# Conditioned linear attention, multi-timescale gating and quantised gated feed-forward block

A Trainium2 kernel in Tile, and a series of changes to it. Each change is traced through the code, then its result is given.

Each of the B batches passes through `attention`, `cond2` and `ffn`; the 512-column banks fix T at 512 and C at 256, so `NT` is 4 and `KC` is 2. TensorE writes matmuls and transposes into PSUM: five one-bank `ps` slots, one two-bank `pe` slot and one `po` bank. ScalarE and VectorE empty those banks into SBUF tiles of the pools `cp`, `p1` and `p2`, GpSimd does some elementwise work, and `load_input` fetches the next batch on the sync queue. `attention` and `ffn` are generators, and `in_turns` alternates the code of `ffn(b)` and `attention(b + 1)` at their `yield` lines. The framework derives all semaphores from tile accesses, and a tile reuses a slot only after every access to the slot's earlier tile.

## The inputs

The reference program's inputs, by name, type and shape:

~~~text
x: float32 [8, 512, 256]
itok_B_0_7: int32 [8]
condB_tauraws: float32 [8]
cond_256: float32 [8, 64]
condB_bn2: float32 [8]
cond_1024: float32 [8, 256]
L0_cond_weight: float32 [8, 256, 256]
L0_cond_bias: float32 [8, 256]
L0_attn_Wq: float32 [256, 256]
L0_attn_Wk: float32 [256, 256]
L0_attn_Wv: float32 [256, 256]
L0_attn_Wo: float32 [256, 256]
L0_attn_G1: float32 [256, 16]
L0_attn_G2: float32 [16, 256]
L0_attn_gamma: float32 [256]
L0_attn_beta: float32 [256]
L0_attn_theta: float32 [16, 1, 16]
L0_cond2_tau_ctx: float32 []
L0_cond2_Wg: float32 [256, 512]
L0_cond2_bg: float32 [256]
L0_cond2_Wn1: float32 [64, 256]
L0_cond2_bn1: float32 [64]
L0_cond2_Wsoma: float32 [256, 256]
L0_cond2_bsoma: float32 [256]
L0_cond2_Wtemp: float32 [256, 256]
L0_cond2_btemp: float32 [256]
L0_cond2_Wout: float32 [256, 256]
L0_cond2_gamma: float32 [256]
L0_cond2_beta: float32 [256]
L0_ffn_w_gate: float32 [1024, 256]
L0_ffn_w_up: float32 [1024, 256]
L0_ffn_w_down: float32 [256, 1024]
~~~

## The kernel

This version passes the check below.

~~~python
from contextlib import ExitStack
import concourse.bass as bass
import concourse.tile as tile
from concourse import mybir
from concourse.masks import make_identity
from concourse._compat import with_exitstack
F32 = mybir.dt.float32
BF = mybir.dt.bfloat16
I32 = mybir.dt.int32
AF = mybir.ActivationFunctionType
ALU = mybir.AluOpType
AX = mybir.AxisListType
P = 128
EPS = 1e-5
MAGIC = 12582912.0
TWO_PI_1 = 6.28125
TWO_PI_2 = 0.001934051513671875
TWO_PI_3 = 1.2556659146e-06
INV_TWO_PI = 0.15915494309189535
HALF_PI = 1.5707963267948966
PI_BELOW = 3.1415925
@with_exitstack
def adaln_attn_ffn_kernel(ctx: ExitStack, tc: tile.TileContext, a: dict, out: bass.AP):
    nc = tc.nc
    x = a["x"]
    B, T, C = x.shape
    NT = T // P
    KC = C // P
    NS = a["weightT"].shape[0]
    H, HD = 16, 16
    NG = 4
    D = a["blend"].shape[0]
    HN = a["wn1T"].shape[1]
    INNER = a["w_gateT"].shape[1]
    KI = INNER // P
    cp = ctx.enter_context(tc.tile_pool(name="const", bufs=1))
    ps = ctx.enter_context(tc.tile_pool(name="ps", bufs=5, space=bass.MemoryType.PSUM))
    ps_e = ctx.enter_context(tc.tile_pool(name="ps_e", bufs=1, space=bass.MemoryType.PSUM))
    ps_o = ctx.enter_context(tc.tile_pool(name="ps_o", bufs=1, space=bass.MemoryType.PSUM))
    p1 = ctx.enter_context(tc.tile_pool(name="p1", bufs=1))
    p2 = ctx.enter_context(tc.tile_pool(name="p2", bufs=2))
    p3 = ctx.enter_context(tc.tile_pool(name="p3", bufs=3))
    def bank(name, dtype=F32):
        return ps.tile([P, 512 if dtype == F32 else 1024], dtype, tag="ps", name=name)
    ident = cp.tile([P, P], F32, name="ident")
    make_identity(nc, ident)
    ident_bf = cp.tile([P, P], BF, name="ident_bf")
    nc.vector.tensor_copy(ident_bf, ident)
    ones = cp.tile([P, P], F32, name="ones")
    nc.vector.memset(ones, 1.0)
    eps_col = cp.tile([P, 1], F32, name="eps_col")
    nc.vector.memset(eps_col, EPS)
    tri = cp.tile([P, P], F32, name="tri")
    nc.gpsimd.affine_select(
        out=tri, in_=ones, pattern=[[1, P]], compare_op=ALU.is_ge, fill=0.0, base=0, channel_multiplier=-1
    )
    bdmask = cp.tile([P, 4 * HD], F32, name="bdmask")
    nc.vector.memset(bdmask, 0.0)
    for j in range(4):
        nc.vector.memset(bdmask[32 * j : 32 * (j + 1), j * HD : (j + 1) * HD], 1.0)
    sid_t = cp.tile([1, B], I32, name="sid_t")
    nc.sync.dma_start(sid_t, a["sid"].rearrange("(o n) -> o n", o=1))
    def load_input(b):
        xs = p2.tile([P, NT, C], F32, tag="x", name=f"x_{b}")
        nc.sync.dma_start(xs, x[b].rearrange("(t p) c -> p t c", p=P))
        sid = nc.sync.value_load(sid_t[0:1, b : b + 1], min_val=0, max_val=NS - 1)
        wt = p2.tile([P, KC, C], F32, tag="wt", name=f"wt_{b}")
        nc.sync.dma_start(
            wt,
            a["weightT"].rearrange("s (k p) o -> s p k o", p=P)[bass.ds(sid, 1)].rearrange("s p k o -> (s p) k o"),
        )
        bt = p2.tile([P, KC], F32, tag="bt", name=f"bt_{b}")
        nc.sync.dma_start(bt, a["biasT"][bass.ds(sid, 1)].rearrange("s p k -> (s p) k"))
        return xs, wt, bt
    first_input = load_input(0)
    def load_w(name, src, pool=cp, tag=None, eng=nc.scalar):
        rows, cols = src.shape
        t = pool.tile([P, rows // P, cols], F32, tag=tag or name, name=name)
        eng.dma_start(t, src.rearrange("(k p) n -> p k n", p=P))
        return t
    def load_row(name, src):
        t = cp.tile([P, src.shape[0]], F32, name=name)
        nc.scalar.dma_start(t, src.partition_broadcast(P))
        return t
    theta_c = cp.tile([P, NG], F32, name="theta_c")
    nc.scalar.dma_start(theta_c, a["theta_c"])
    wdup = {}
    for n in ("wq", "wk"):
        raw = load_w(n + "_raw", a[n], p2, "gate")
        t = cp.tile([P, KC, H, 2, HD], F32, name=n + "_d")
        for e in range(2):
            nc.gpsimd.tensor_copy(t[:, :, :, e, :], raw.rearrange("p k (h d) -> p k h d", d=HD))
        wdup[n] = t.rearrange("p k h e d -> p k (h e d)")
    wv = load_w("wv", a["wv"])
    wo = load_w("wo", a["wo"])
    g1 = load_w("g1", a["g1"])
    g2 = cp.tile([HD, C], F32, name="g2")
    nc.scalar.dma_start(g2, a["g2"])
    gamma_a = load_row("gamma_a", a["gamma_a"])
    beta_a = load_row("beta_a", a["beta_a"])
    cs = cp.tile([P, NG, T], F32, name="cs")
    pos = p1.tile([P, T], F32, tag="h1", name="pos")
    nc.gpsimd.iota(pos, pattern=[[1, T]], base=0, channel_multiplier=0, allow_small_or_imprecise_dtypes=True)
    row_i = p1.tile([P, 1], I32, tag="row_i", name="row_i")
    nc.gpsimd.iota(row_i, pattern=[[0, 1]], base=0, channel_multiplier=1)
    nc.vector.tensor_scalar(row_i, row_i, 16, None, ALU.bitwise_and)
    is_cos = p1.tile([P, 1], F32, tag="is_cos", name="is_cos")
    nc.vector.tensor_scalar(is_cos, row_i, -1.0 / 16.0, 1.0, ALU.mult, ALU.add)
    quarter = p1.tile([P, 1], F32, tag="quarter", name="quarter")
    nc.vector.tensor_scalar(quarter, is_cos, 0.25, None, ALU.mult)
    half_pi = p1.tile([P, 1], F32, tag="half_pi", name="half_pi")
    nc.vector.tensor_scalar(half_pi, is_cos, HALF_PI, None, ALU.mult)
    for g in range(NG):
        ang = p2.tile([P, T], F32, tag="kT", name=f"ang_{g}")
        nc.vector.tensor_scalar(ang, pos, theta_c[:, g : g + 1], None, ALU.mult)
        turns = p2.tile([P, T], F32, tag="qT", name=f"turns_{g}")
        nc.vector.tensor_scalar(turns, ang, INV_TWO_PI, quarter, ALU.mult, ALU.add)
        nc.vector.tensor_scalar(turns, turns, MAGIC, -MAGIC, ALU.add, ALU.add)
        for part in (TWO_PI_1, TWO_PI_2, TWO_PI_3):
            nc.vector.scalar_tensor_tensor(ang, turns, -part, ang, ALU.mult, ALU.add)
        nc.vector.tensor_scalar(ang, ang, half_pi, PI_BELOW, ALU.add, ALU.min)
        nc.vector.tensor_scalar(ang, ang, -PI_BELOW, None, ALU.max)
        nc.scalar.activation(cs[:, g, :], ang, AF.Sin)
    vz_bufs = []
    for i in range(2):
        vz = cp.tile([P, NT, H // 2, 4, HD], F32, name=f"vz{i}")
        nc.gpsimd.memset(vz, 0.0)
        vz_bufs.append(vz)
    def chunk(t):
        return slice(t * P, (t + 1) * P)
    def layer_stats(src, mv_row):
        st = p3.tile([P, nc.vector.BN_STATS_DIM], F32, tag="bn", name="bn")
        nc.vector.bn_stats(st, src)
        nc.vector.bn_aggr(mv_row, st)
    def layer_rstd(mv, name):
        r = p2.tile([P, NT], F32, tag="rstd", name=name)
        nc.scalar.activation(r, mv[:, :, 1], AF.Sqrt, bias=eps_col)
        nc.vector.reciprocal(r, r)
        return r
    def attention(b, xs, wt, bt, done):
        xT = p1.tile([P, KC, T], F32, tag="xog", name=f"xT_{b}")
        for k in range(KC):
            pt = bank(f"pxT_{b}_{k}")
            for t in range(NT):
                nc.tensor.transpose(pt[:, chunk(t)], xs[:, t, chunk(k)], ident)
            nc.scalar.copy(xT[:, k, :], pt)
        yT = p1.tile([P, KC, T], F32, tag="yT", name=f"yT_{b}")
        for o in range(KC):
            py = bank(f"py_{b}_{o}")
            for k in range(KC):
                nc.tensor.matmul(py, wt[:, k, chunk(o)], xT[:, k, :], start=k == 0, stop=k == KC - 1)
            nc.scalar.activation(yT[:, o, :], py, AF.Identity, bias=bt[:, o : o + 1])
        nc.gpsimd.tensor_add(xs, xs, beta_a.unsqueeze(1).to_broadcast([P, NT, C]))
        vz = vz_bufs[b % 2]
        for t in range(0, NT, 2):
            pv = bank(f"pv_{b}_{t}").rearrange("p (t c) -> p t c", t=2)
            for u in range(2):
                for k in range(KC):
                    nc.tensor.matmul(
                        pv[:, u, :], yT[:, k, chunk(t + u)], wv[:, k, :], start=k == 0, stop=k == KC - 1
                    )
            for u in range(2):
                nc.scalar.copy(vz[:, t + u, :, 0:4:3, :], pv[:, u, :].rearrange("p (a e d) -> p a e d", e=2, d=HD))
        yield
        aT = p1.tile([P, KC, T], F32, tag="aT", name=f"aT_{b}")
        for g in range(NG):
            qk = []
            for n in ("wk", "wq"):
                pq = bank(f"p{n}_{b}_{g}")
                for k in range(KC):
                    nc.tensor.matmul(pq, wdup[n][:, k, chunk(g)], yT[:, k, :], start=k == 0, stop=k == KC - 1)
                sg = p2.tile([P, T], F32, tag="sg", name=f"sg{n}_{b}_{g}")
                nc.scalar.activation(sg, pq, AF.Sigmoid)
                nc.vector.tensor_mul(sg, pq, sg)
                dst = p2.tile([P, T], F32, tag=n[1] + "T", name=f"{n[1]}T_{b}_{g}")
                nc.gpsimd.tensor_mul(dst, sg, cs[:, g, :])
                qk.append(dst)
            kT, qT = qk
            pk = bank(f"pk_{b}_{g}")[:, : (NT - 1) * P]
            for c in range(NT - 1):
                nc.tensor.transpose(pk[:, chunk(c)], kT[:, chunk(c)], ident)
            kt = p2.tile([P, (NT - 1) * P], F32, tag="kt", name=f"kt_{b}_{g}")
            nc.scalar.copy(kt, pk)
            pst = bank(f"pst_{b}_{g}")[:, : (NT - 1) * 64].rearrange("p (c f) -> p c f", f=64)
            for c in range(NT - 1):
                nc.tensor.matmul(
                    pst[:, c, :], kt[:, chunk(c)], vz[:, c, 2 * g : 2 * g + 2, 0:4:3, :], start=True, stop=True
                )
            st = p2.tile([P, NT - 1, 64], F32, tag="st", name=f"st_{b}_{g}")
            nc.vector.tensor_mul(st, pst, bdmask.unsqueeze(1).to_broadcast([P, NT - 1, 64]))
            for c in range(1, NT - 1):
                nc.gpsimd.tensor_add(st[:, c, :], st[:, c, :], st[:, c - 1, :])
            if g % 2 == 0:
                po = ps_o.tile([P, T], F32, tag="po", name=f"po_{b}_{g}")
            for hh in range(2):
                pe = ps_e.tile([P, 2, T], F32, tag="pe", name=f"pe_{b}_{g}_{hh}")
                for c in range(NT):
                    for e in range(2):
                        r = slice(32 * (2 * hh + e), 32 * (2 * hh + e) + 32)
                        nc.tensor.matmul(pe[:, e, chunk(c)], kT[r, chunk(c)], qT[r, chunk(c)], start=True, stop=True)
                et = p2.tile([P, 2 * NT, P], F32, tag="et", name=f"et_{b}_{g}_{hh}")
                nc.vector.tensor_mul(
                    et,
                    pe.rearrange("p e (c n) -> p (e c) n", n=P),
                    tri.unsqueeze(1).to_broadcast([P, 2 * NT, P]),
                )
                q0 = 32 * (2 * (g % 2) + hh)
                for c in range(NT):
                    dst = po[q0 : q0 + 32, chunk(c)]
                    if c:
                        nc.tensor.matmul(
                            dst, st[:, c - 1, 32 * hh : 32 * hh + 32], qT[:, chunk(c)], start=True, stop=False
                        )
                    for e in range(2):
                        nc.tensor.matmul(
                            dst,
                            vz[:, c, 2 * g + hh, 2 * e : 2 * e + 2, :].rearrange("p e d -> p (e d)"),
                            et[:, e * NT + c, :],
                            start=c == 0 and e == 0,
                            stop=e == 1,
                        )
            if g % 2 == 1:
                nc.scalar.copy(aT[:, g // 2, :], po)
            yield
        pg = bank(f"pg_{b}")
        for k in range(KC):
            nc.tensor.matmul(pg[:HD, :], g1[:, k, :], yT[:, k, :], start=k == 0, stop=k == KC - 1)
        g1T = p1.tile([HD, T], F32, tag="g1T", name=f"g1T_{b}")
        nc.scalar.copy(g1T, pg[:HD, :])
        og = p1.tile([P, NT, C], F32, tag="xog", name=f"og_{b}")
        mv = p2.tile([P, NT, 2], F32, tag="mv", name=f"mv_{b}")
        for t in range(0, NT, 2):
            pgt = bank(f"pgt_{b}_{t}").rearrange("p (t c) -> p t c", t=2)
            for u in range(2):
                nc.tensor.matmul(pgt[:, u, :], g1T[:, chunk(t + u)], g2, start=True, stop=True)
            gate = p2.tile([P, 2, C], F32, tag="gate", name=f"gate_{b}_{t}")
            nc.scalar.activation(gate, pgt, AF.Sigmoid)
            pw = bank(f"pw_{b}_{t}").rearrange("p (t c) -> p t c", t=2)
            for u in range(2):
                for k in range(KC):
                    nc.tensor.matmul(
                        pw[:, u, :], aT[:, k, chunk(t + u)], wo[:, k, :], start=k == 0, stop=k == KC - 1
                    )
            nc.vector.tensor_mul(og[:, t : t + 2, :], pw, gate)
            for u in range(2):
                layer_stats(og[:, t + u, :], mv[:, t + u, :])
            yield
        rstd = layer_rstd(mv, f"rstd_a{b}")
        x2 = p2.tile([P, NT, C], F32, tag="x2", name=f"x2_{b}")
        for t in range(NT):
            nc.vector.scalar_tensor_tensor(
                og[:, t, :], og[:, t, :], mv[:, t, 0:1], gamma_a, ALU.subtract, ALU.mult
            )
            nc.vector.scalar_tensor_tensor(
                x2[:, t, :], og[:, t, :], rstd[:, t : t + 1], xs[:, t, :], ALU.mult, ALU.add
            )
        done.append(x2)
    w = {}
    def setup_cond2():
        for n in ("wgT", "wn1T", "wsomaT", "wtempT", "woutT"):
            w[n] = load_w(n, a[n], eng=nc.gpsimd)
        for n in ("bg", "gamma_c", "beta_c"):
            w[n] = load_row(n, a[n])
        w["wn2"] = cp.tile([HN + 1, D], F32, name="wn2")
        nc.gpsimd.dma_start(w["wn2"][:HN, :], a["wn2T"])
        nc.gpsimd.dma_start(w["wn2"][HN : HN + 1, :], a["bn2"].rearrange("(o d) -> o d", o=1))
        w["bn1"] = cp.tile([HN, 1], F32, name="bn1")
        nc.gpsimd.dma_start(w["bn1"], a["bn1"].rearrange("(p o) -> p o", o=1))
        for n in ("bsoma", "btemp"):
            w[n] = cp.tile([P, KC], F32, name=n)
            nc.gpsimd.dma_start(w[n], a[n])
        def softplus(tau, shape, name):
            e = p1.tile(shape, F32, tag=name + "_e", name=name + "_e")
            nc.vector.scalar_tensor_tensor(e, tau, -1.0, tau, ALU.mult, ALU.max)
            nc.scalar.activation(e, e, AF.Exp, scale=-1.0)
            nc.scalar.activation(e, e, AF.Ln, bias=1.0)
            sp = cp.tile(shape, F32, name=name)
            nc.vector.scalar_tensor_tensor(sp, tau, 0.0, e, ALU.max, ALU.add)
            return sp
        tau = p1.tile([P, D + 1], F32, tag="tau", name="tau")
        nc.gpsimd.dma_start(tau, a["taus"].partition_broadcast(P))
        tau_d = p1.tile([D, 1], F32, tag="tau_d", name="tau_d")
        nc.gpsimd.dma_start(tau_d, a["taus"][:D].rearrange("(p o) -> p o", o=1))
        sp = softplus(tau, [P, D + 1], "sp")
        nsp = cp.tile([P, D + 1], F32, name="nsp")
        nc.vector.tensor_scalar(nsp, sp, -1.0, None, ALU.mult)
        sp_d = softplus(tau_d, [D, 1], "sp_d")
        nsp_d = cp.tile([D, 1], F32, name="nsp_d")
        nc.vector.tensor_scalar(nsp_d, sp_d, -1.0, None, ALU.mult)
        w["alpha"] = cp.tile([P, 1], F32, name="alpha")
        nc.scalar.activation(w["alpha"], nsp[:, D : D + 1], AF.Exp)
        lag = p1.tile([P, P], F32, tag="lag", name="lag")
        nc.gpsimd.iota(lag, pattern=[[1, P]], base=0, channel_multiplier=-1, allow_small_or_imprecise_dtypes=True)
        nc.vector.tensor_scalar(lag, lag, 0.0, None, ALU.max)
        w["decay"] = cp.tile([P, D, P], F32, name="decay")
        for d in range(D):
            nc.scalar.activation(w["decay"][:, d, :], lag, AF.Exp, scale=nsp[:, d : d + 1])
        nc.gpsimd.tensor_mul(w["decay"], w["decay"], tri.unsqueeze(1).to_broadcast([P, D, P]))
        left = p1.tile([P, 1], F32, tag="left", name="left")
        nc.gpsimd.iota(left, pattern=[[0, 1]], base=P - 1, channel_multiplier=-1, allow_small_or_imprecise_dtypes=True)
        w["tail"] = cp.tile([P, D], F32, name="tail")
        nc.vector.tensor_scalar(w["tail"], nsp[:, :D], left, None, ALU.mult)
        nc.scalar.activation(w["tail"], w["tail"], AF.Exp)
        ahead = p1.tile([D, P], F32, tag="ahead", name="ahead")
        nc.gpsimd.iota(ahead, pattern=[[1, P]], base=1, channel_multiplier=0, allow_small_or_imprecise_dtypes=True)
        w["head"] = cp.tile([D, P], F32, name="head")
        nc.scalar.activation(w["head"], ahead, AF.Exp, scale=nsp_d)
        w["over"] = cp.tile([D, 1], F32, name="over")
        nc.scalar.activation(w["over"], nsp_d, AF.Exp, scale=float(P))
        bw = cp.tile([P, D, C], F32, name="bw")
        nc.gpsimd.dma_start(
            bw.rearrange("p d c -> p (d c)"), a["blend"].rearrange("d c -> (d c)").partition_broadcast(P)
        )
        red = p1.tile([P, C], F32, tag="red", name="red")
        nc.vector.tensor_reduce(red, bw.rearrange("p d c -> p c d"), AX.X, ALU.max)
        nc.vector.tensor_sub(bw, bw, red.unsqueeze(1).to_broadcast([P, D, C]))
        nc.scalar.activation(bw, bw, AF.Exp)
        nc.vector.tensor_reduce(red, bw.rearrange("p d c -> p c d"), AX.X, ALU.add)
        nc.vector.reciprocal(red, red)
        nc.vector.tensor_mul(bw, bw, red.unsqueeze(1).to_broadcast([P, D, C]))
        w["bw"] = bw
        w["bw_d"] = cp.tile([D, C], F32, name="bw_d")
        for d in range(D):
            nc.sync.dma_start(w["bw_d"][d : d + 1, :], bw[0:1, d, :])
    def cond2(b, x2):
        xT = p1.tile([P, KC, T], F32, tag="x2T", name=f"x2T_{b}")
        cT = p1.tile([P, KC, T], F32, tag="cT", name=f"cT_{b}")
        for k in range(KC):
            pt = bank(f"px2T_{b}_{k}")
            for t in range(NT):
                nc.tensor.transpose(pt[:, chunk(t)], x2[:, t, chunk(k)], ident)
            nc.scalar.copy(xT[:, k, :], pt)
            nc.vector.tensor_tensor_scan(
                cT[:, k, :], w["alpha"].to_broadcast([P, T]), xT[:, k, :], 0.0, ALU.mult, ALU.add
            )
        ph = bank(f"ph_{b}")
        for k in range(KC):
            nc.tensor.matmul(ph[:HN, :], w["wn1T"][:, k, :], xT[:, k, :], start=k == 0, stop=k == KC - 1)
        h1 = p1.tile([HN + 1, T], F32, tag="h1", name=f"h1_{b}")
        nc.gpsimd.memset(h1[HN : HN + 1, :], 1.0)
        nc.scalar.activation(h1[:HN, :], ph[:HN, :], AF.Gelu, bias=w["bn1"])
        soma = p1.tile([P, KC, T], F32, tag="soma", name=f"soma_{b}")
        for o in range(KC):
            pso = bank(f"pso_{b}_{o}")
            for k in range(KC):
                nc.tensor.matmul(pso, w["wsomaT"][:, k, chunk(o)], xT[:, k, :], start=k == 0, stop=k == KC - 1)
            nc.scalar.activation(soma[:, o, :], pso, AF.Gelu, bias=w["bsoma"][:, o : o + 1])
        pm = bank(f"pm_{b}")[:, : NT * D].rearrange("p (t d) -> p t d", t=NT)
        for t in range(NT):
            nc.tensor.matmul(pm[:, t, :], h1[:, chunk(t)], w["wn2"], start=True, stop=True)
        mod = p2.tile([P, NT, D], F32, tag="mod", name=f"mod_{b}")
        nc.scalar.activation(mod, pm, AF.Sigmoid)
        nc.vector.tensor_scalar(mod, mod, 0.5, None, ALU.add)
        modt = p2.tile([P, NT, D], F32, tag="modt", name=f"modt_{b}")
        nc.gpsimd.tensor_mul(modt, mod, w["tail"].unsqueeze(1).to_broadcast([P, NT, D]))
        gated = p1.tile([P, NT, C], F32, tag="gated", name=f"gated_{b}")
        for t in range(0, NT, 2):
            pwg = bank(f"pwg_{b}_{t}").rearrange("p (t c) -> p t c", t=2)
            for u in range(2):
                for k in range(2 * KC):
                    src = xT if k < KC else cT
                    nc.tensor.matmul(
                        pwg[:, u, :],
                        src[:, k % KC, chunk(t + u)],
                        w["wgT"][:, k, :],
                        start=k == 0,
                        stop=k == 2 * KC - 1,
                    )
            gt = gated[:, t : t + 2, :]
            nc.vector.tensor_add(gt, pwg, w["bg"].unsqueeze(1).to_broadcast([P, 2, C]))
            nc.scalar.activation(gt, gt, AF.Sigmoid)
            nc.vector.tensor_mul(gt, gt, x2[:, t : t + 2, :])
        carry = p1.tile([D, NT, C], F32, tag="carry", name=f"carry_{b}")
        nc.gpsimd.memset(carry[:, 0, :], 0.0)
        for t in range(NT - 1):
            pc = bank(f"pc_{b}_{t}")[:D, :C]
            nc.tensor.matmul(pc, modt[:, t, :], gated[:, t, :], start=True, stop=True)
            if t == 0:
                nc.vector.tensor_mul(carry[:, 1, :], pc, w["bw_d"])
            else:
                fresh = p2.tile([D, C], F32, tag="fresh", name=f"fresh_{b}_{t}")
                nc.vector.tensor_mul(fresh, pc, w["bw_d"])
                nc.vector.scalar_tensor_tensor(
                    carry[:, t + 1, :], carry[:, t, :], w["over"], fresh, ALU.mult, ALU.add
                )
        tempT = p1.tile([P, KC, T], F32, tag="cT", name=f"tempT_{b}")
        for t in range(0, NT, 2):
            ptr = bank(f"ptr_{b}_{t}")
            for d in range(D):
                gd = p2.tile([P, 2, C], F32, tag="gd", name=f"gd_{b}_{t}_{d}")
                for u in range(2):
                    nc.vector.scalar_tensor_tensor(
                        gd[:, u, :],
                        gated[:, t + u, :],
                        mod[:, t + u, d : d + 1],
                        w["bw"][:, d, :],
                        ALU.mult,
                        ALU.mult,
                    )
                nc.tensor.matmul(
                    ptr, w["decay"][:, d, :], gd.rearrange("p t c -> p (t c)"), start=d == 0, stop=False
                )
            nc.tensor.matmul(
                ptr, w["head"], carry[:, t : t + 2, :].rearrange("p t c -> p (t c)"), start=False, stop=True
            )
            temp = p2.tile([P, 2, C], F32, tag="gate", name=f"temp_{b}_{t}")
            nc.scalar.copy(temp.rearrange("p t c -> p (t c)"), ptr)
            ptt = bank(f"ptt_{b}_{t}").rearrange("p (k n) -> p k n", k=KC)
            for k in range(KC):
                for u in range(2):
                    nc.tensor.transpose(ptt[:, k, chunk(u)], temp[:, u, chunk(k)], ident)
            nc.scalar.copy(tempT[:, :, t * P : (t + 2) * P], ptt)
        for o in range(KC):
            pgt = bank(f"ptg_{b}_{o}")
            for k in range(KC):
                nc.tensor.matmul(pgt, w["wtempT"][:, k, chunk(o)], tempT[:, k, :], start=k == 0, stop=k == KC - 1)
            gate = p2.tile([P, T], F32, tag="gate", name=f"tgate_{b}_{o}")
            nc.scalar.activation(gate, pgt, AF.Sigmoid, bias=w["btemp"][:, o : o + 1])
            nc.gpsimd.tensor_mul(soma[:, o, :], soma[:, o, :], gate)
        c2 = p1.tile([P, NT, C], F32, tag="c2", name=f"c2_{b}")
        mv = p2.tile([P, NT, 2], F32, tag="mvc", name=f"mvc_{b}")
        for t in range(0, NT, 2):
            pw = bank(f"pwo_{b}_{t}").rearrange("p (t c) -> p t c", t=2)
            for u in range(2):
                for k in range(KC):
                    nc.tensor.matmul(
                        pw[:, u, :], soma[:, k, chunk(t + u)], w["woutT"][:, k, :], start=k == 0, stop=k == KC - 1
                    )
            nc.scalar.copy(c2[:, t : t + 2, :], pw)
            for u in range(2):
                layer_stats(c2[:, t + u, :], mv[:, t + u, :])
        rstd = layer_rstd(mv, f"rstd_c{b}")
        for t in range(NT):
            nc.vector.scalar_tensor_tensor(
                c2[:, t, :], c2[:, t, :], mv[:, t, 0:1], w["gamma_c"], ALU.subtract, ALU.mult
            )
            nc.vector.scalar_tensor_tensor(
                c2[:, t, :], c2[:, t, :], rstd[:, t : t + 1], w["beta_c"], ALU.mult, ALU.add
            )
        return c2
    def setup_ffn():
        w["wstep"] = cp.tile([P, 3], F32, name="wstep")
        for i, n in enumerate(("w_gateT", "w_upT", "w_downT")):
            rows, cols = a[n].shape
            half = rows // P // 2
            src = a[n].rearrange("(s k p) n -> s p k n", p=P, s=2)
            raws = []
            sums = p2.tile([P, 2], F32, tag="sums", name=f"sums_{i}")
            for s in range(2):
                raw = p2.tile([P, half * cols], F32, tag="h", name=f"{n}_raw_{s}")
                nc.gpsimd.dma_start(raw.rearrange("p (k n) -> p k n", k=half), src[s])
                nc.vector.tensor_reduce(sums[:, s : s + 1], raw, AX.X, ALU.add, apply_absolute_value=True)
                raws.append(raw)
            pt = bank(f"pwsum_{i}")
            for s in range(2):
                nc.tensor.matmul(pt[:, :1], ones, sums[:, s : s + 1], start=s == 0, stop=s == 1)
            mean = p2.tile([P, 1], F32, tag="wmean", name=f"wmean_{i}")
            nc.vector.tensor_scalar(mean, pt[:, :1], 1.0 / (rows * cols), 1e-5, ALU.mult, ALU.max)
            nc.vector.tensor_scalar(w["wstep"][:, i : i + 1], mean, 1.0 / 127.0, None, ALU.mult)
            inv = p2.tile([P, 1], F32, tag="winv", name=f"winv_{i}")
            nc.vector.reciprocal(inv, mean)
            q = cp.tile([P, rows // P, cols], BF, name=n)
            for s, raw in enumerate(raws):
                nc.vector.tensor_scalar(raw, raw, inv, 1.0, ALU.mult, ALU.min)
                nc.vector.tensor_scalar(raw, raw, -1.0, MAGIC, ALU.max, ALU.add)
                nc.vector.tensor_scalar(
                    q[:, s * half : (s + 1) * half, :].rearrange("p k n -> p (k n)"), raw, -MAGIC, None, ALU.add
                )
            w[n] = q
    def act_scales(amax, shape, name):
        nc.vector.tensor_scalar(amax, amax, 1e-5, None, ALU.max)
        inv = p2.tile(shape, F32, tag="inv" + name[0], name=name)
        nc.vector.reciprocal(inv, amax)
        nc.vector.tensor_scalar(inv, inv, 127.0, None, ALU.mult)
        return inv
    def ffn(b, c2, x2):
        amax = p2.tile([P, NT], F32, tag="amax", name=f"amax_{b}")
        nc.vector.tensor_reduce(amax, c2, AX.X, ALU.max, apply_absolute_value=True)
        inv = act_scales(amax, [P, NT], f"c_inv_{b}")
        steps = p2.tile([P, 2, NT], F32, tag="steps", name=f"steps_{b}")
        for i in range(2):
            nc.vector.tensor_scalar(steps[:, i, :], amax, w["wstep"][:, i : i + 1], None, ALU.mult)
        cq = p1.tile([P, NT, C], BF, tag="cq", name=f"cq_{b}")
        for t in range(NT):
            nc.vector.tensor_scalar(c2[:, t, :], c2[:, t, :], inv[:, t : t + 1], MAGIC, ALU.mult, ALU.add)
        nc.vector.tensor_scalar(cq, c2, -MAGIC, None, ALU.add)
        pt = bank(f"pcq_{b}", BF).rearrange("p (k n) -> p k n", k=KC)
        for k in range(KC):
            for t in range(NT):
                nc.tensor.transpose(pt[:, k, chunk(t)], cq[:, t, chunk(k)], ident_bf)
        cqT = p2.tile([P, KC, T], BF, tag="cqT", name=f"cqT_{b}")
        nc.scalar.copy(cqT, pt)
        yield
        for t in range(NT):
            h = p2.tile([P, INNER], F32, tag="h", name=f"h_{b}_{t}")
            for j in range(INNER // 512):
                cols = slice(j * 512, (j + 1) * 512)
                pgu = []
                for n in ("w_gateT", "w_upT"):
                    pm = bank(f"p{n}_{b}_{t}_{j}")
                    for k in range(KC):
                        nc.tensor.matmul(pm, cqT[:, k, chunk(t)], w[n][:, k, cols], start=k == 0, stop=k == KC - 1)
                    pgu.append(pm)
                sig = p2.tile([P, 512], F32, tag="sig", name=f"sig_{b}_{t}_{j}")
                nc.scalar.activation(sig, pgu[0], AF.Sigmoid, scale=steps[:, 0, t : t + 1])
                nc.vector.scalar_tensor_tensor(sig, pgu[0], steps[:, 0, t : t + 1], sig, ALU.mult, ALU.mult)
                nc.vector.scalar_tensor_tensor(h[:, cols], pgu[1], steps[:, 1, t : t + 1], sig, ALU.mult, ALU.mult)
            yield
            hmax = p2.tile([P, 1], F32, tag="hmax", name=f"hmax_{b}_{t}")
            nc.vector.tensor_reduce(hmax, h, AX.X, ALU.max, apply_absolute_value=True)
            hinv = act_scales(hmax, [P, 1], f"h_inv_{b}_{t}")
            hstep = p2.tile([P, 1], F32, tag="hstep", name=f"hstep_{b}_{t}")
            nc.vector.tensor_scalar(hstep, hmax, w["wstep"][:, 2:3], None, ALU.mult)
            nc.vector.tensor_scalar(h, h, hinv, MAGIC, ALU.mult, ALU.add)
            hq = p2.tile([P, INNER], BF, tag="hq", name=f"hq_{b}_{t}")
            nc.vector.tensor_scalar(hq, h, -MAGIC, None, ALU.add)
            pt = bank(f"phq_{b}_{t}", BF)
            for k in range(KI):
                nc.tensor.transpose(pt[:, chunk(k)], hq[:, chunk(k)], ident_bf)
            hqT = p2.tile([P, INNER], BF, tag="hqT", name=f"hqT_{b}_{t}")
            nc.scalar.copy(hqT, pt)
            pd = bank(f"pd_{b}_{t}")[:, :C]
            for k in range(KI):
                nc.tensor.matmul(pd, hqT[:, chunk(k)], w["w_downT"][:, k, :], start=k == 0, stop=k == KI - 1)
            res = p2.tile([P, C], F32, tag="res", name=f"res_{b}_{t}")
            nc.vector.scalar_tensor_tensor(res, pd, hstep, x2[:, t, :], ALU.mult, ALU.add)
            nc.sync.dma_start(out[b, chunk(t), :], res)
            yield
    def in_turns(*stages):
        stages = list(stages)
        while stages:
            for g in list(stages):
                if next(g, stages) is stages:
                    stages.remove(g)
    done = []
    in_turns(attention(0, *first_input, done))
    setup_cond2()
    for b in range(B):
        x2 = done.pop()
        nxt = load_input(b + 1) if b + 1 < B else None
        c2 = cond2(b, x2)
        if b == 0:
            setup_ffn()
        if nxt:
            in_turns(ffn(b, c2, x2), attention(b + 1, *nxt, done))
        else:
            in_turns(ffn(b, c2, x2))
def kernel(**inputs):
    import numpy as np
    import concourse.bacc as bacc
    from concourse.bass_utils import run_bass_kernel_spmd
    i = {k: np.asarray(v) for k, v in inputs.items()}
    L = "L0_"
    blocks = lambda v: v.reshape(*v.shape[:-1], -1, P).swapaxes(-1, -2)
    theta = i[L + "attn_theta"].reshape(4, 4, 1, 16)
    theta = np.broadcast_to(theta, (4, 4, 2, 16)).reshape(4, P).T
    laid = {
        "x": i["x"],
        "sid": i["itok_B_0_7"],
        "weightT": i[L + "cond_weight"].transpose(0, 2, 1),
        "biasT": blocks(i[L + "cond_bias"]),
        "wq": i[L + "attn_Wq"],
        "wk": i[L + "attn_Wk"],
        "wv": i[L + "attn_Wv"],
        "wo": i[L + "attn_Wo"],
        "g1": i[L + "attn_G1"],
        "g2": i[L + "attn_G2"],
        "gamma_a": i[L + "attn_gamma"],
        "beta_a": i[L + "attn_beta"],
        "theta_c": theta,
        "taus": np.concatenate([i["condB_tauraws"], i[L + "cond2_tau_ctx"].reshape(1)]),
        "wgT": i[L + "cond2_Wg"].T,
        "bg": i[L + "cond2_bg"],
        "wn1T": i[L + "cond2_Wn1"].T,
        "bn1": i[L + "cond2_bn1"],
        "wn2T": i["cond_256"].T,
        "bn2": i["condB_bn2"],
        "blend": i["cond_1024"],
        "wsomaT": i[L + "cond2_Wsoma"].T,
        "bsoma": blocks(i[L + "cond2_bsoma"]),
        "wtempT": i[L + "cond2_Wtemp"].T,
        "btemp": blocks(i[L + "cond2_btemp"]),
        "woutT": i[L + "cond2_Wout"].T,
        "gamma_c": i[L + "cond2_gamma"],
        "beta_c": i[L + "cond2_beta"],
        "w_gateT": i[L + "ffn_w_gate"].T,
        "w_upT": i[L + "ffn_w_up"].T,
        "w_downT": i[L + "ffn_w_down"].T,
    }
    nc = bacc.Bacc("TRN2", target_bir_lowering=False, num_devices=1)
    arrays, aps = {}, {}
    for name, v in laid.items():
        v = np.ascontiguousarray(v)
        arrays[f"in_{name}_dram"] = v
        aps[name] = nc.dram_tensor(f"in_{name}_dram", v.shape, mybir.dt.from_np(v.dtype), kind="ExternalInput").ap()
    shape = i["x"].shape
    out = nc.dram_tensor("out_0_dram", shape, F32, kind="ExternalOutput").ap()
    with tile.TileContext(nc) as tc:
        adaln_attn_ffn_kernel(tc, aps, out)
    r = run_bass_kernel_spmd(nc, [arrays], core_ids=[0])
    return r.results[0]["out_0_dram"]
~~~

## The check

Each version is built for the chip and then run in the instruction-level simulator with its race detector on. The run must end, and the outputs must be finite and agree with the reference within bounds. A version can fail by a data race (a PSUM bank conflict among them), a semaphore race, a deadlock, NaN or inf, wrong values, a read of memory that it has not written, or a refusal by the build. The simulator fills memory that was never written with NaN and refuses most reads of bytes that still belong to an earlier tile. Tile gives a tile its slot at its first write; tiles of one tag take their slots in the order in which the code first writes them, while other ready work may be reordered; a deadlock over slots is found when the kernel is built.

## Change 1, to the kernel above

~~~diff
--- before.py
+++ after.py
@@ -322,7 +322,7 @@
         w["bw_d"] = cp.tile([D, C], F32, name="bw_d")
         for d in range(D):
             nc.sync.dma_start(w["bw_d"][d : d + 1, :], bw[0:1, d, :])
-    def cond2(b, x2):
+    def cond2(b, x2, done):
         xT = p1.tile([P, KC, T], F32, tag="x2T", name=f"x2T_{b}")
         cT = p1.tile([P, KC, T], F32, tag="cT", name=f"cT_{b}")
         for k in range(KC):
@@ -353,6 +353,7 @@
         nc.vector.tensor_scalar(mod, mod, 0.5, None, ALU.add)
         modt = p2.tile([P, NT, D], F32, tag="modt", name=f"modt_{b}")
         nc.gpsimd.tensor_mul(modt, mod, w["tail"].unsqueeze(1).to_broadcast([P, NT, D]))
+        yield
         gated = p1.tile([P, NT, C], F32, tag="gated", name=f"gated_{b}")
         for t in range(0, NT, 2):
             pwg = bank(f"pwg_{b}_{t}").rearrange("p (t c) -> p t c", t=2)
@@ -370,6 +371,7 @@
             nc.vector.tensor_add(gt, pwg, w["bg"].unsqueeze(1).to_broadcast([P, 2, C]))
             nc.scalar.activation(gt, gt, AF.Sigmoid)
             nc.vector.tensor_mul(gt, gt, x2[:, t : t + 2, :])
+            yield
         carry = p1.tile([D, NT, C], F32, tag="carry", name=f"carry_{b}")
         nc.gpsimd.memset(carry[:, 0, :], 0.0)
         for t in range(NT - 1):
@@ -410,6 +412,7 @@
                 for u in range(2):
                     nc.tensor.transpose(ptt[:, k, chunk(u)], temp[:, u, chunk(k)], ident)
             nc.scalar.copy(tempT[:, :, t * P : (t + 2) * P], ptt)
+            yield
         for o in range(KC):
             pgt = bank(f"ptg_{b}_{o}")
             for k in range(KC):
@@ -417,6 +420,7 @@
             gate = p2.tile([P, T], F32, tag="gate", name=f"tgate_{b}_{o}")
             nc.scalar.activation(gate, pgt, AF.Sigmoid, bias=w["btemp"][:, o : o + 1])
             nc.gpsimd.tensor_mul(soma[:, o, :], soma[:, o, :], gate)
+        yield
         c2 = p1.tile([P, NT, C], F32, tag="c2", name=f"c2_{b}")
         mv = p2.tile([P, NT, 2], F32, tag="mvc", name=f"mvc_{b}")
         for t in range(0, NT, 2):
@@ -437,7 +441,7 @@
             nc.vector.scalar_tensor_tensor(
                 c2[:, t, :], c2[:, t, :], rstd[:, t : t + 1], w["beta_c"], ALU.mult, ALU.add
             )
-        return c2
+        done.append(c2)
     def setup_ffn():
         w["wstep"] = cp.tile([P, 3], F32, name="wstep")
         for i, n in enumerate(("w_gateT", "w_upT", "w_downT")):
@@ -526,25 +530,23 @@
             nc.vector.scalar_tensor_tensor(res, pd, hstep, x2[:, t, :], ALU.mult, ALU.add)
             nc.sync.dma_start(out[b, chunk(t), :], res)
             yield
-    def in_turns(*stages):
-        stages = list(stages)
-        while stages:
-            for g in list(stages):
-                if next(g, stages) is stages:
-                    stages.remove(g)
-    done = []
-    in_turns(attention(0, *first_input, done))
+    def rest(b, x2):
+        made = []
+        yield from cond2(b, x2, made)
+        yield from ffn(b, made[0], x2)
+    made = []
+    for _ in attention(0, *first_input, made):
+        pass
     setup_cond2()
+    setup_ffn()
     for b in range(B):
-        x2 = done.pop()
-        nxt = load_input(b + 1) if b + 1 < B else None
-        c2 = cond2(b, x2)
-        if b == 0:
-            setup_ffn()
-        if nxt:
-            in_turns(ffn(b, c2, x2), attention(b + 1, *nxt, done))
-        else:
-            in_turns(ffn(b, c2, x2))
+        now = rest(b, made.pop())
+        if b + 1 < B:
+            for _ in attention(b + 1, *load_input(b + 1), made):
+                next(now, None)
+                next(now, None)
+        for _ in now:
+            pass
 def kernel(**inputs):
     import numpy as np
     import concourse.bacc as bacc
~~~

This change makes `cond2` a generator, chains it with `ffn` in `rest`, moves `setup_ffn` ahead of the loop, and advances `rest` two steps per step of the next `attention`. Two things are to be checked: whether every tile of a tag shared with `attention`, such as `gate` or `rstd`, has its readers issued before its slot is needed again, and whether `made[0]` holds `c2` before `ffn` takes it.

In `attention`, `gate` is written by a Sigmoid activation and read by `nc.vector.tensor_mul(og[:, t : t + 2, :], pw, gate)`. In `cond2`, `temp` is read by four transposes, and the later `gate` by `nc.gpsimd.tensor_mul(soma[:, o, :], soma[:, o, :], gate)`. Each reader stands before the next `yield`. `rstd` is read by the loop after `layer_rstd`, with no `yield` between. `pwg`, `ptr`, `ptt` and `ptg` are also read before the `yield` that follows them. No tile of a shared tag is left unread at a switch, so every slot's readers are issued before it is needed again.

`rest` binds its own local `made`, and `yield from cond2(b, x2, made)` ends only after `done.append(c2)`. `made[0]` is evaluated after that. `attention` has 7 yields, so `now` is advanced 14 steps while there is a next batch; `cond2` has 6 yields, so `c2` is appended in step 7. The outer `made` holds only `x2`, popped before the next `attention` starts, and `for _ in now:` issues whatever remains of `now`.

Verdict: it passes the check.

Result: the version passed the check.

## Change 2, to the kernel above

~~~diff
--- before.py
+++ after.py
@@ -137,7 +137,7 @@
         nc.scalar.activation(r, mv[:, :, 1], AF.Sqrt, bias=eps_col)
         nc.vector.reciprocal(r, r)
         return r
-    def attention(b, xs, wt, bt, done):
+    def attention(b, xs, wt, bt):
         xT = p1.tile([P, KC, T], F32, tag="xog", name=f"xT_{b}")
         for k in range(KC):
             pt = bank(f"pxT_{b}_{k}")
@@ -161,7 +161,6 @@
                     )
             for u in range(2):
                 nc.scalar.copy(vz[:, t + u, :, 0:4:3, :], pv[:, u, :].rearrange("p (a e d) -> p a e d", e=2, d=HD))
-        yield
         aT = p1.tile([P, KC, T], F32, tag="aT", name=f"aT_{b}")
         for g in range(NG):
             qk = []
@@ -221,7 +220,6 @@
                         )
             if g % 2 == 1:
                 nc.scalar.copy(aT[:, g // 2, :], po)
-            yield
         pg = bank(f"pg_{b}")
         for k in range(KC):
             nc.tensor.matmul(pg[:HD, :], g1[:, k, :], yT[:, k, :], start=k == 0, stop=k == KC - 1)
@@ -244,7 +242,6 @@
             nc.vector.tensor_mul(og[:, t : t + 2, :], pw, gate)
             for u in range(2):
                 layer_stats(og[:, t + u, :], mv[:, t + u, :])
-            yield
         rstd = layer_rstd(mv, f"rstd_a{b}")
         x2 = p2.tile([P, NT, C], F32, tag="x2", name=f"x2_{b}")
         for t in range(NT):
@@ -254,7 +251,7 @@
             nc.vector.scalar_tensor_tensor(
                 x2[:, t, :], og[:, t, :], rstd[:, t : t + 1], xs[:, t, :], ALU.mult, ALU.add
             )
-        done.append(x2)
+        return x2
     w = {}
     def setup_cond2():
         for n in ("wgT", "wn1T", "wsomaT", "wtempT", "woutT"):
@@ -490,7 +487,6 @@
                 nc.tensor.transpose(pt[:, k, chunk(t)], cq[:, t, chunk(k)], ident_bf)
         cqT = p2.tile([P, KC, T], BF, tag="cqT", name=f"cqT_{b}")
         nc.scalar.copy(cqT, pt)
-        yield
         for t in range(NT):
             h = p2.tile([P, INNER], F32, tag="h", name=f"h_{b}_{t}")
             for j in range(INNER // 512):
@@ -505,7 +501,6 @@
                 nc.scalar.activation(sig, pgu[0], AF.Sigmoid, scale=steps[:, 0, t : t + 1])
                 nc.vector.scalar_tensor_tensor(sig, pgu[0], steps[:, 0, t : t + 1], sig, ALU.mult, ALU.mult)
                 nc.vector.scalar_tensor_tensor(h[:, cols], pgu[1], steps[:, 1, t : t + 1], sig, ALU.mult, ALU.mult)
-            yield
             hmax = p2.tile([P, 1], F32, tag="hmax", name=f"hmax_{b}_{t}")
             nc.vector.tensor_reduce(hmax, h, AX.X, ALU.max, apply_absolute_value=True)
             hinv = act_scales(hmax, [P, 1], f"h_inv_{b}_{t}")
@@ -525,26 +520,17 @@
             res = p2.tile([P, C], F32, tag="res", name=f"res_{b}_{t}")
             nc.vector.scalar_tensor_tensor(res, pd, hstep, x2[:, t, :], ALU.mult, ALU.add)
             nc.sync.dma_start(out[b, chunk(t), :], res)
-            yield
-    def in_turns(*stages):
-        stages = list(stages)
-        while stages:
-            for g in list(stages):
-                if next(g, stages) is stages:
-                    stages.remove(g)
-    done = []
-    in_turns(attention(0, *first_input, done))
-    setup_cond2()
+    inp = first_input
     for b in range(B):
-        x2 = done.pop()
-        nxt = load_input(b + 1) if b + 1 < B else None
+        x2 = attention(b, *inp)
+        if b + 1 < B:
+            inp = load_input(b + 1)
+        if b == 0:
+            setup_cond2()
         c2 = cond2(b, x2)
         if b == 0:
             setup_ffn()
-        if nxt:
-            in_turns(ffn(b, c2, x2), attention(b + 1, *nxt, done))
-        else:
-            in_turns(ffn(b, c2, x2))
+        ffn(b, c2, x2)
 def kernel(**inputs):
     import numpy as np
     import concourse.bacc as bacc
~~~

This change removes every `yield` and `in_turns`, so `attention`, `cond2` and `ffn` run in sequence as plain functions, with `load_input(b + 1)` issued after `attention(b)`. Two things are to be checked: whether the `x`, `wt` and `x2` slots reused by a later batch have all their earlier readers issued first, and whether `attention` returns `x2` directly with no `yield` left in it or in `ffn`.

The tags `x`, `wt` and `x2` each have two slots in `p2`. `load_input(b + 1)` is issued after `attention(b)` and takes the slots of batch b - 1. The readers there were the `pxT` transposes, the in-place `nc.gpsimd.tensor_add(xs, xs, ...)`, the `py` matmuls and the final `scalar_tensor_tensor` into `x2`, all inside `attention(b - 1)`. The tile `x2` of batch b takes the slot of batch b - 2, last read by the four `res` lines of `ffn(b - 2)`. That call returned before `attention(b - 1)` began. Every reader of a reused slot is therefore issued before its new first write, and the framework's waits do the rest.

`attention` held three `yield` lines: after the `vz` copies, at the end of the `g` loop, and after `layer_stats`. `ffn` held three: after `cqT`, after `h`, and after the store to `out`. The diff deletes all six, and `cond2` never had one. Each call therefore runs its body, `return x2` hands over the tile, and `ffn(b, c2, x2)` issues its four stores per batch.

Verdict: it passes the check.

Result: the version passed the check.

## Change 3, on top of change 2

~~~diff
--- before.py
+++ after.py
@@ -501,6 +501,7 @@
                 nc.scalar.activation(sig, pgu[0], AF.Sigmoid, scale=steps[:, 0, t : t + 1])
                 nc.vector.scalar_tensor_tensor(sig, pgu[0], steps[:, 0, t : t + 1], sig, ALU.mult, ALU.mult)
                 nc.vector.scalar_tensor_tensor(h[:, cols], pgu[1], steps[:, 1, t : t + 1], sig, ALU.mult, ALU.mult)
+            yield
             hmax = p2.tile([P, 1], F32, tag="hmax", name=f"hmax_{b}_{t}")
             nc.vector.tensor_reduce(hmax, h, AX.X, ALU.max, apply_absolute_value=True)
             hinv = act_scales(hmax, [P, 1], f"h_inv_{b}_{t}")
~~~

This change puts one `yield` back into `ffn`, between the loop that fills `h` and the reduction into `hmax`, and leaves the call `ffn(b, c2, x2)` as it stands. Two things are to be checked: whether `h` keeps its slot from its writes to its reads after the `yield`, and whether the call in the batch loop executes the body of `ffn` so that `out` is written.

The tag `h` has two slots in `p2`. One `t` fills its tile through `nc.vector.scalar_tensor_tensor(h[:, cols], pgu[1], ...)`, and `tensor_reduce` into `hmax`, the in-place `tensor_scalar` and the one into `hq` then read it. The tile that needs the same slot comes two values of `t` later, after those readers in the text. The slot would be kept across the `yield`.

The call is another matter. In Python a `yield` anywhere in a `def` makes it a generator function. In the version it starts from, `ffn` had none and the call executed the body. Now the bare statement `ffn(b, c2, x2)` builds a generator object and discards it before its first line runs. The only line that stores the output, `nc.sync.dma_start(out[b, chunk(t), :], res)`, is in that body, four times per batch.

For every `b`, `attention` and `cond2` still issue their work, but no store to `out` exists in the program. The output keeps its fill of NaN in every element.

Verdict: it produces NaN or inf.

Result: the version produced NaN or inf.

~~~text
output 0 (8, 512, 256): relative error nan (under 2e-2 is asked for); farthest at (0, 0, 0): nan for -2.37355375289917; 1048576 of 1048576 elements are not finite
~~~

## Change 4, to the kernel above

~~~diff
--- before.py
+++ after.py
@@ -161,7 +161,6 @@
                     )
             for u in range(2):
                 nc.scalar.copy(vz[:, t + u, :, 0:4:3, :], pv[:, u, :].rearrange("p (a e d) -> p a e d", e=2, d=HD))
-        yield
         aT = p1.tile([P, KC, T], F32, tag="aT", name=f"aT_{b}")
         for g in range(NG):
             qk = []
@@ -490,7 +489,6 @@
                 nc.tensor.transpose(pt[:, k, chunk(t)], cq[:, t, chunk(k)], ident_bf)
         cqT = p2.tile([P, KC, T], BF, tag="cqT", name=f"cqT_{b}")
         nc.scalar.copy(cqT, pt)
-        yield
         for t in range(NT):
             h = p2.tile([P, INNER], F32, tag="h", name=f"h_{b}_{t}")
             for j in range(INNER // 512):
~~~

This change removes the `yield` after the `vz` copies in `attention` and the one after the `cqT` copy in `ffn`, lengthening the first turn of each. Two things are to be checked: whether each `ps` bank has its last reader issued before the rotation needs its slot under the new interleaving, and whether `po`, held across a `yield`, is safe from the other stage's writes.

The tag `ps` has five slots. In `ffn`, the two `pgu` banks of one `j` are read by the `sig` activation and the two `scalar_tensor_tensor` lines before the next `j`; `phq` is read by the copy to `hqT`, and `pd` by the line that writes `res`. In `attention`, `pq`, `pk`, `pst`, `pg`, `pgt` and `pw` are each read a few lines after they are filled. At every remaining `yield` no `ps` bank awaits a reader, and at most two are live inside a turn. Five slots serve any interleaving of these turns.

`po` comes from `ps_o`, a separate pool with one bank that `ffn` never uses. Group 0 fills partitions 0 to 63 and group 1 fills 64 to 127, since `q0` is 0, 32, 64, 96. A `start=True` matmul clears accumulate bits only in its own bank and 32-partition quadrants, as the PSUM page of the Trainium skill states, so `ffn` matmuls issued at the switch leave `po` intact. `nc.scalar.copy(aT[:, g // 2, :], po)` then reads it before group 2 needs the slot.

Verdict: it passes the check.

Result: the version passed the check.

## Change 5, to the kernel above

~~~diff
--- before.py
+++ after.py
@@ -505,7 +505,6 @@
                 nc.scalar.activation(sig, pgu[0], AF.Sigmoid, scale=steps[:, 0, t : t + 1])
                 nc.vector.scalar_tensor_tensor(sig, pgu[0], steps[:, 0, t : t + 1], sig, ALU.mult, ALU.mult)
                 nc.vector.scalar_tensor_tensor(h[:, cols], pgu[1], steps[:, 1, t : t + 1], sig, ALU.mult, ALU.mult)
-            yield
             hmax = p2.tile([P, 1], F32, tag="hmax", name=f"hmax_{b}_{t}")
             nc.vector.tensor_reduce(hmax, h, AX.X, ALU.max, apply_absolute_value=True)
             hinv = act_scales(hmax, [P, 1], f"h_inv_{b}_{t}")
~~~

This change removes the `yield` between filling `h` and reducing it into `hmax`, so each `t` of `ffn` runs as one turn. Two things are to be checked: whether the `ps` banks of the longer turn are freed in an order the five slots can serve, and whether `in_turns` still drives `attention` to `done.append(x2)` when the two generators end after different numbers of turns.

One `t` of `ffn` now uses six `ps` banks in one turn: a gate and an up bank for each of two `j`, then `phq`, then `pd`. Each pair is read by the activation into `sig` and the two `scalar_tensor_tensor` lines of its own `j`; `phq` is read by `nc.scalar.copy(hqT, pt)` before `pd` is written. When the sixth bank needs a slot, the readers of the first five are already issued, and none of them depends on `pd`. The `res` line reads `pd` before the turn ends, so five slots are enough and no bank crosses to `attention` unread.

`ffn` now has 1 + 4 = 5 yields, and `attention` has 1 + 4 + 2 = 7. In round six `next(g, stages)` ends `ffn`, returns the sentinel list, and `stages.remove(g)` drops it; the loop walks the copy `list(stages)`, so `attention` still gets its turn. `while stages:` continues with `attention` alone. In round eight it runs `layer_rstd`, fills `x2`, executes `done.append(x2)` and is removed. `done.pop()` in the next batch finds that tile.

Verdict: it passes the check.

Result: the version passed the check.
